# A change to a kernel

A Trainium2 kernel in raw Bass. Each change is traced through the code before it is run; then its result is given, and at the end why.

## The inputs

From the reference program:

~~~python
kernel_name = 'mk_seq_postln_d2_jaxref_r8_ebc5c9'
~~~

The reference program's inputs, by name, type and shape:

~~~text
L0_attn_x: float32 [16, 256, 128]
L0_attn_W_in: float32 [256, 128]
L0_attn_b_in: float32 [256]
L0_attn_conv_w: float32 [256, 1, 4]
L0_attn_conv_b: float32 [256]
L0_attn_W_x: float32 [64, 256]
L0_attn_b_x: float32 [64]
L0_attn_W_dt: float32 [64, 256]
L0_attn_b_dt: float32 [64]
L0_attn_A_log: float32 [64]
L0_attn_D_mat: float32 [64, 256]
L0_attn_W_out: float32 [128, 256]
L0_attn_b_out: float32 [128]
L0_ffn_router_gate: float32 [8, 128]
L0_ffn_w_gate: float32 [8, 512, 128]
L0_ffn_router_up: float32 [8, 128]
L0_ffn_w_up: float32 [8, 512, 128]
L0_ffn_router_down: float32 [8, 512]
L0_ffn_w_down: float32 [8, 128, 512]
L1_attn_ln_gamma: float32 [128]
L1_attn_ln_beta: float32 [128]
L1_attn_W_in: float32 [512, 128]
L1_attn_conv_w: float32 [256, 1, 4]
L1_attn_conv_b: float32 [256]
L1_attn_W_out: float32 [128, 256]
L1_attn_A: float32 [16, 16]
L1_attn_Bm: float32 [16, 256]
L1_attn_Cm: float32 [16, 256]
L1_ffn_Wqkv: float32 [6, 128, 3072]
L1_ffn_q_scale: float32 [6, 64]
L1_ffn_k_scale: float32 [6, 64]
L1_ffn_Wo: float32 [6, 1024, 128]
L1_ffn_ln_g: float32 [6, 128]
L1_ffn_ln_b: float32 [6, 128]
L1_ffn_W1: float32 [6, 128, 682]
L1_ffn_b1: float32 [6, 682]
L1_ffn_W2: float32 [6, 341, 128]
L1_ffn_b2: float32 [6, 128]
~~~

## The kernel

This version passes the check below. Parts that the changes do not touch are left out, as marked.

~~~python
from contextlib import ExitStack
import numpy as np
import concourse.bass as bass
from concourse import mybir
F32 = mybir.dt.float32
BF16 = mybir.dt.bfloat16
I32 = mybir.dt.int32
U32 = mybir.dt.uint32
ALU = mybir.AluOpType
ACT = mybir.ActivationFunctionType
AX = mybir.AxisListType
NSEQ, L, D, P = 16, 256, 128, 128
T = L // P
DI = 256
CI = DI // P
TAPS = 4
S0, S1 = 64, 16
NE, FI = 8, 512
CF = FI // P
# ... lines 20 to 23 left out
HALF = D // 2
HC = 3
EPS = 1e-5
ROUNDS = 3
RS = 1 + 4 * ROUNDS
VRS = 3 + 3 * ROUNDS
MAGIC = float(0x5F3759DF)
class Steps:
    def __init__(self, ctx, nc, name, steps):
        self.sem = ctx.enter_context(nc.semaphore(name))
        self.index, k = {}, 0
        for s in steps.split():
            s, _, m = s.partition("*")
            k += int(m or 1)
            self.index[s] = k
        self.per = k
    def passed(self, n):
        return n * self.per
    def at(self, step, n, back=0):
        return n * self.per + (self.index[step] - back)
def later(n):
    return not isinstance(n, int) or n > 0
def each_sequence(eng, body):
    body(0)
    with eng.Fori(1, NSEQ) as s:
        body(s)
def at_rest(eng):
    eng.nop(nofuse=True)
def newton_rsqrt(eng, st, n, step, y, var, h, t):
    def own(k):
        count = st.at(step, n, RS - k)
        if not isinstance(count, int) or count > 0:
            eng.wait_ge(st.sem, count)
            at_rest(eng)
    own(0)
    eng.tensor_scalar(h, var, -0.5, 0.0, ALU.mult, ALU.add).then_inc(st.sem, 1)
    for r in range(ROUNDS):
        if r:
            own(1 + 4 * r)
        eng.tensor_tensor(t, y, y, ALU.mult).then_inc(st.sem, 1)
        own(2 + 4 * r)
        eng.tensor_tensor(t, t, h, ALU.mult).then_inc(st.sem, 1)
        own(3 + 4 * r)
        eng.tensor_scalar(t, t, 1.0, 1.5, ALU.mult, ALU.add).then_inc(st.sem, 1)
        own(4 + 4 * r)
        eng.tensor_tensor(y, y, t, ALU.mult).then_inc(st.sem, 1)
def vector_rsqrt(v, st, n, step, y, var, h, t):
    def own(k):
        v.wait_ge(st.sem, st.at(step, n, VRS - k))
    own(0)
    v.tensor_scalar(y.bitcast(I32), var.bitcast(I32), 1, None, ALU.logical_shift_right).then_inc(st.sem, 1)
    v.tensor_scalar(h, var, -0.5, None, ALU.mult).then_inc(st.sem, 1)
    own(1)
    v.tensor_scalar(y.bitcast(I32), y.bitcast(I32), -1.0, MAGIC, ALU.mult, ALU.add).then_inc(st.sem, 1)
    for r in range(ROUNDS):
        own(3 + 3 * r)
        v.tensor_tensor(t, y, y, ALU.mult).then_inc(st.sem, 1)
        own(4 + 3 * r)
        v.tensor_tensor(t, t, h, ALU.mult).then_inc(st.sem, 1)
        own(5 + 3 * r)
        v.scalar_tensor_tensor(y, t, 1.5, y, ALU.add, ALU.mult).then_inc(st.sem, 1)
def layernorm_stats(v, st, n, src, stats, mv, step_in):
    for t in range(T):
        v.bn_stats(stats[:, t, :], src(t)).then_inc(st.sem, 1)
    v.wait_ge(st.sem, st.at(step_in + "bn", n))
    at_rest(v)
    for t in range(T):
        v.bn_aggr(mv[:, t, :], stats[:, t, :]).then_inc(st.sem, 1)
def rsqrt_seed(v, st, n, pre, var, bits):
    v.tensor_scalar(bits, var, 1, None, ALU.logical_shift_right).then_inc(st.sem, 1)
    v.wait_ge(st.sem, st.at(pre + "sh", n))
    v.tensor_scalar(bits, bits, -1.0, MAGIC, ALU.mult, ALU.add).then_inc(st.sem, 1)
def program(nc, I, out):
    top = ExitStack()
    with top:
        X = top.enter_context(nc.sbuf_tensor("X", [P, NSEQ, T, D], F32))
        ident = top.enter_context(nc.sbuf_tensor("ident", [P, P], F32))
        ssm_phase(nc, I, X, ident)
        moe_phase(nc, I, X, ident)
        ssm2_phase(nc, I, X, ident)
        transformer_phase(nc, I, X, ident, out)
def tools(nc):
    ctx = ExitStack()
    def sb(name, shape, dt=F32):
        return ctx.enter_context(nc.sbuf_tensor(name, shape, dt))
    def ps(name, shape, dt=F32):
        return ctx.enter_context(nc.psum_tensor(name, shape, dt))
# ... lines 111 to 288 stand in the diff
        wg = sb("b_wg", [P, NE, FI])
        wu = sb("b_wu", [P, NE, FI])
        wd = sb("b_wd", [P, CF, NE * D])
        rgu = sb("b_rgu", [P, 2 * NE])
        rd = sb("b_rd", [P, CF, NE])
        iota = sb("b_iota", [P, NE])
        xst = [sb(f"b_xst{i}", [P, L]) for i in range(2)]
        xT = sb("b_xT", [P, L])
        lg = sb("b_lg", [P, 3 * T, NE])
        mx = sb("b_mx", [P, 3 * T, 8])
        ix = sb("b_ix", [P, 3 * T, 8], U32)
        ixf = sb("b_ixf", [P, 3 * T, 8])
        df = sb("b_df", [P, 3 * T])
        ex = sb("b_ex", [P, 3 * T])
        sm = sb("b_sm", [P, 3 * T])
        pr = sb("b_pr", [P, 2, 3 * T])
        oh = sb("b_oh", [P, 3 * T, NE])
        o2 = sb("b_o2", [P, 3 * T, NE])
        cb = sb("b_cb", [P, 3 * T, NE])
        xc = sb("b_xc", [P, T, 2 * NE, D])
        xcT = [sb(f"b_xcT{i}", [P, 2 * NE, L]) for i in range(2)]
        sig = sb("b_sig", [P, CF * L])
        it = sb("b_it", [P, CF, L])
        acc = sb("b_acc", [P, T, D])
        stats = sb("b_stats", [P, T, 6])
        mv = sb("b_mv", [P, T, 2])
        ve = sb("b_ve", [P, T])
        y = sb("b_y", [P, T])
        h = sb("b_h", [P, T])
        tt = sb("b_t", [P, T])
        pg = ps("b_pg", [P, CF * L])
        pu = ps("b_pu", [P, CF * L])
        pd = ps("b_pd", [P, NE * D])
        pm = [ps("b_pm0", [P, 512]), ps("b_pm1", [P, 512])]
        pdown = [pg, pd]
        loaded = ctx.enter_context(nc.semaphore("b_loaded"))
        route = "mx*{0} ix*{0} xf df sm p0 p1 oh*{0} o2*{0} cb"
        pr_ = Steps(ctx, nc, "b_pe_r", f"xt lg ct*{2 * NE}")
        vr = Steps(ctx, nc, "b_dve_r", "lc " + route.format(2 * T) + f" xc*{T * 2 * NE}")
        ar = Steps(ctx, nc, "b_act_r", f"xT ex ctc*{2 * NE}")
        gr = Steps(ctx, nc, "b_pool_r", "st")
        pm_ = Steps(ctx, nc, "b_pe_m", "g*2 u ld d0 d1")
        vm = Steps(ctx, nc, "b_dve_m", "gu lc " + route.format(T) + f" acc0*{NE} acc1*{NE} bn*2 ag*2 ve nw*{VRS} out*2")
        am_ = Steps(ctx, nc, "b_act_m", "sig*2 ex")
        LOADS = 6
        block = ctx.enter_context(nc.Block())
        def passes(run, eng):
            run((0, 0), None)
            run((1, 1), (0, 0))
            with eng.Fori(0, (NSEQ - 2) // 2) as i:
                for p in range(2):
                    n = 2 * i + (2 + p)
                    run((n, p), (n - 1, 1 - p))
            run(None, (NSEQ - 1, 1))
        @block.sync
        def _(e):
            for dst, src in [(rgu[:, :], I["b_rgu"]), (iota[:, :], I["iota"]), (rd[:, :, :], I["b_rd"]),
                             (wg[:, :, :], I["b_wg"]), (wu[:, :, :], I["b_wu"]), (wd[:, :, :], I["b_wd"])]:
                e.dma_start(dst, src).then_inc(loaded, 16)
        @block.gpsimd
        def _(e):
            def run(R, M):
                if R:
                    n, p = R
                    if not isinstance(n, int) or n >= 2:
                        e.wait_ge(vm.sem, vm.at("acc1", n - 2))
                        at_rest(e)
                    e.tensor_copy(xst[p][:, :], X[:, n, :, :].rearrange("p t d -> p (t d)")).then_inc(gr.sem, 1)
            passes(run, e)
        @block.vector
        def _(e):
            e.wait_ge(loaded, 16 * LOADS)
            def top2(st, act, n, a, b):
                e.wait_ge(st.sem, st.at("lc", n))
                at_rest(e)
# ... lines 364 to 366 left out
                at_rest(e)
# ... lines 368 to 371 left out
                e.tensor_tensor(df[:, a:b], mx[:, a:b, 1], mx[:, a:b, 0], ALU.subtract).then_inc(st.sem, 1)
                e.wait_ge(act.sem, act.at("ex", n))
                e.tensor_scalar(sm[:, a:b], ex[:, a:b], 1.0, None, ALU.add).then_inc(st.sem, 1)
                e.wait_ge(st.sem, st.at("sm", n))
                e.reciprocal(pr[:, 0, a:b], sm[:, a:b]).then_inc(st.sem, 1)
                e.wait_ge(st.sem, st.at("p0", n))
                e.tensor_tensor(pr[:, 1, a:b], pr[:, 0, a:b], ex[:, a:b], ALU.mult).then_inc(st.sem, 1)
                e.wait_ge(st.sem, st.at("p1", n))
                for j in range(a, b):
                    e.tensor_scalar(oh[:, j, :], iota[:, :], ixf[:, j, 0:1], pr[:, 0, j:j + 1], ALU.is_equal, ALU.mult)\
                        .then_inc(st.sem, 1)
                for j in range(a, b):
                    e.tensor_scalar(o2[:, j, :], iota[:, :], ixf[:, j, 1:2], pr[:, 1, j:j + 1], ALU.is_equal, ALU.mult)\
                        .then_inc(st.sem, 1)
                e.wait_ge(st.sem, st.at("o2", n))
                e.tensor_tensor(cb[:, a:b, :], oh[:, a:b, :], o2[:, a:b, :], ALU.add).then_inc(st.sem, 1)
                e.wait_ge(st.sem, st.at("cb", n))
            def run(R, M):
                if R:
                    n, p = R
                    e.wait_ge(pr_.sem, pr_.at("lg", n))
                    e.tensor_copy(lg[:, 0:2 * T, :], pm[1][:, 0:2 * T * NE].rearrange("p (j n) -> p j n", n=NE))\
                        .then_inc(vr.sem, 1)
                    top2(vr, ar, n, 0, 2 * T)
                    for x in range(2 * NE):
                        for t in range(T):
                            j = 2 * t + x // NE
                            e.tensor_scalar(xc[:, t, x, :], xst[p][:, t * D:(t + 1) * D], cb[:, j, x % NE:x % NE + 1],
                                            None, ALU.mult).then_inc(vr.sem, 1)
                if M:
# ... lines 402 to 404 left out
                    e.tensor_tensor(it[:, :, :].rearrange("p c l -> p (c l)"), pu[:, :], sig[:, :], ALU.mult).then_inc(vm.sem, 1)
# ... lines 406 to 409 left out
                    for t in range(T):
                        e.wait_ge(pm_.sem, pm_.at(f"d{t}", m))
                        for x in range(NE):
                            if x:
                                e.wait_ge(vm.sem, vm.at(f"acc{t}", m, NE - x))
                            e.scalar_tensor_tensor(acc[:, t, :], pdown[t][:, x * D:(x + 1) * D], cb[:, 2 * T + t, x:x + 1],
                                                   acc[:, t, :] if x else xst[p][:, t * D:(t + 1) * D],
                                                   ALU.mult, ALU.add).then_inc(vm.sem, 1)
                    e.wait_ge(vm.sem, vm.at("acc1", m))
                    layernorm_stats(e, vm, m, lambda t: acc[:, t, :], stats, mv, "")
                    e.wait_ge(vm.sem, vm.at("ag", m))
                    e.tensor_scalar(ve[:, :], mv[:, :, 1], EPS, None, ALU.add).then_inc(vm.sem, 1)
                    vector_rsqrt(e, vm, m, "nw", y[:, :], ve[:, :], h[:, :], tt[:, :])
                    e.wait_ge(vm.sem, vm.at("nw", m))
                    for t in range(T):
                        e.tensor_scalar(X[:, m, t, :], acc[:, t, :], mv[:, t, 0:1], y[:, t:t + 1], ALU.subtract, ALU.mult)\
# ... lines 426 to 428 left out
        def _(e):
            def run(R, M):
                if R:
                    n, p = R
                    e.wait_ge(pr_.sem, pr_.at("xt", n))
                    e.activation(xT[:, :], pm[0][:, 0:L], ACT.Copy).then_inc(ar.sem, 1)
                    e.wait_ge(vr.sem, vr.at("df", n))
                    e.activation(ex[:, 0:2 * T], df[:, 0:2 * T], ACT.Exp).then_inc(ar.sem, 1)
                if M:
                    m, q = M
                    for j in range(2):
                        e.wait_ge(pm_.sem, pm_.at("g", m, 1 - j))
                        if j == 0 and later(m):
                            e.wait_ge(vm.sem, vm.at("gu", m - 1))
                        e.activation(sig[:, j * 512:(j + 1) * 512], pg[:, j * 512:(j + 1) * 512], ACT.Silu).then_inc(am_.sem, 1)
                if R:
                    for x in range(2 * NE):
                        e.wait_ge(pr_.sem, pr_.at("ct", n, 2 * NE - 1 - x))
                        e.activation(xcT[p][:, x, :], pm[x % 2][:, 0:L], ACT.Copy).then_inc(ar.sem, 1)
                if M:
                    e.wait_ge(vm.sem, vm.at("df", m))
                    e.activation(ex[:, 2 * T:3 * T], df[:, 2 * T:3 * T], ACT.Exp).then_inc(am_.sem, 1)
            passes(run, e)
        @block.tensor
        def _(e):
            e.wait_ge(loaded, 16 * LOADS)
            def run(R, M):
                def r_xt():
                    if R:
                        n, p = R
                        e.wait_ge(gr.sem, gr.at("st", n))
                        if later(n):
                            e.wait_ge(ar.sem, ar.at("ctc", n - 1))
                        for t in range(T):
                            m = e.transpose(pm[0][:, t * P:(t + 1) * P], xst[p][:, t * P:(t + 1) * P], ident[:, :])
# ... lines 464 to 474 left out
                def r_ct(a, b):
                    if R:
                        n, p = R
                        for x in range(a, b):
                            e.wait_ge(vr.sem, vr.at("xc", n, T * (2 * NE - 1 - x)))
                            if x >= 2:
                                e.wait_ge(ar.sem, ar.at("ctc", n, 2 * NE + 1 - x))
                            for t in range(T):
                                m = e.transpose(pm[x % 2][:, t * P:(t + 1) * P], xc[:, t, x, :], ident[:, :])
                            m.then_inc(pr_.sem, 1)
                def m_experts(r, a, b):
                    if M:
                        m, p = M
                        w, o = ((wg, pg), (wu, pu))[r]
                        if a == 0:
                            if r == 0:
                                e.wait_ge(ar.sem, ar.at("ctc", m))
                                if later(m):
                                    e.wait_ge(vm.sem, vm.at("acc0", m - 1))
                            elif later(m):
# ... lines 495 to 512 left out
                def m_down(t):
                    if M:
                        m, p = M
                        if t and later(m):
# ... lines 517 to 538 left out
def ssm2_phase(nc, I, X, ident):
    ctx, sb, ps = tools(nc)
    NK = 8
    with ctx:
# ... lines 543 to 547 left out
        wot = sb("c_wot", [P, CI, D])
# ... lines 549 to 559 left out
        res = sb("c_res", [P, T, D])
        stats = sb("c_stats", [P, T, 6])
        mv = sb("c_mv", [P, 2, T, 2])
        ve = sb("c_ve", [P, 2, T])
        y = sb("c_y", [P, 2, T])
        h = sb("c_h", [P, T])
        tt = sb("c_t", [P, T])
        px = ps("c_px", [P, 512])
        pc = ps("c_pc", [P, CI, L])
        pz = ps("c_pz", [P, CI, L])
# ... lines 570 to 572 left out
        loaded = ctx.enter_context(nc.semaphore("c_loaded"))
        vset = ctx.enter_context(nc.semaphore("c_vset"))
        pset = ctx.enter_context(nc.semaphore("c_pset"))
        gset = ctx.enter_context(nc.semaphore("c_gset"))
        pe = Steps(ctx, nc, "c_pe", f"xt v conv z dbl*{NK} k y")
        va = Steps(ctx, nc, "c_va", f"Ibn*2 Iag*2 Ive Ish Isd xh*2 v0 hd*{NK} ad*{NK} kc ky res bn*2 ag*2 ve sh sd out*2"
                   .replace(f"hd*{NK} ad*{NK}", " ".join(f"hd{k} ad{k}" for k in range(NK))))
        aa = Steps(ctx, nc, "c_aa", "xn sg*2 sz")
        ga = Steps(ctx, nc, "c_ga", f"Irs*{RS} rs*{RS}")
        LOADS = 9
        block = ctx.enter_context(nc.Block())
        @block.sync
        def _(e):
            for dst, src in [(winT[:, :], I["c_winT"]), (winu[:, :, :], I["c_winu"]),
# ... lines 587 to 589 left out
                e.dma_start(dst, src).then_inc(loaded, 16)
        @block.gpsimd
        def _(e):
            e.memset(xn[:, 0:TAPS - 1], 0.0).then_inc(gset, 1)
            def sequence(s):
                e.wait_ge(va.sem, va.at("Isd", s))
                at_rest(e)
                newton_rsqrt(e, ga, s, "Irs", y[:, 0, :], ve[:, 0, :], h[:, :], tt[:, :])
                e.wait_ge(va.sem, va.at("sd", s))
                e.wait_ge(ga.sem, ga.at("Irs", s))
                at_rest(e)
                newton_rsqrt(e, ga, s, "rs", y[:, 1, :], ve[:, 1, :], h[:, :], tt[:, :])
            each_sequence(e, sequence)
        @block.vector
        def _(e):
            e.wait_ge(loaded, 16 * LOADS)
            for k in range(TAPS):
                e.tensor_tensor(wc[:, k, :], winT[:, 0:DI], cwb[:, k, :], ALU.mult).then_inc(vset, 1)
            e.wait_ge(pset, 1)
            e.tensor_copy(bw[:, :], po[:, 0:S1]).then_inc(vset, 1)
            for k in range(1, NK):
                e.wait_ge(pset, k + 1)
                e.tensor_copy(am[:, k, :, :], pst[0][:, 0:2 * S1].rearrange("p (a b) -> p a b", a=2)).then_inc(vset, 1)
            e.wait_ge(vset, TAPS + NK)
            def sequence(s):
                layernorm_stats(e, va, s, lambda t: X[:, s, t, :], stats, mv[:, 0, :, :], "I")
                e.wait_ge(va.sem, va.at("Iag", s))
                e.tensor_scalar(ve[:, 0, :], mv[:, 0, :, 1], EPS, None, ALU.add).then_inc(va.sem, 1)
                e.wait_ge(va.sem, va.at("Ive", s))
                rsqrt_seed(e, va, s, "I", ve[:, 0, :].bitcast(I32), y[:, 0, :].bitcast(I32))
                e.wait_ge(ga.sem, ga.at("Irs", s))
                for t in range(T):
                    e.tensor_scalar(xh[:, t, :], X[:, s, t, :], mv[:, 0, t, 0:1], y[:, 0, t:t + 1], ALU.subtract, ALU.mult)\
                        .then_inc(va.sem, 1)
                e.wait_ge(pe.sem, pe.at("v", s))
                e.tensor_copy(st[0][:, :], po[0:S1, 0:L]).then_inc(va.sem, 1)
                for k in range(NK):
                    a, b, d = st[k % 2], st[(k + 1) % 2], 1 << k
                    e.wait_ge(va.sem, va.at(f"ad{k - 1}" if k else "v0", s))
                    e.tensor_copy(b[:, 0:d], a[:, 0:d]).then_inc(va.sem, 1)
                    e.wait_ge(pe.sem, pe.at("dbl", s, NK - 1 - k))
                    e.tensor_tensor(b[:, d:L], pst[k % 2][:, 0:L - d], a[:, d:L], ALU.add).then_inc(va.sem, 1)
                e.wait_ge(aa.sem, aa.at("sg", s))
                e.wait_ge(pe.sem, pe.at("k", s))
                e.tensor_tensor(yT[:, :, :], pk[:, :, :], sg[:, :, :], ALU.add).then_inc(va.sem, 1)
                e.wait_ge(va.sem, va.at("kc", s))
                e.wait_ge(aa.sem, aa.at("sz", s))
                e.tensor_tensor(yT[:, :, :], yT[:, :, :], sz[:, :, :], ALU.mult).then_inc(va.sem, 1)
                e.wait_ge(pe.sem, pe.at("y", s))
                e.scalar_tensor_tensor(res[:, :, :], X[:, s, :, :], 2.0, po[:, 0:L].rearrange("p (t d) -> p t d", t=T),
                                       ALU.mult, ALU.add).then_inc(va.sem, 1)
                e.wait_ge(va.sem, va.at("res", s))
                layernorm_stats(e, va, s, lambda t: res[:, t, :], stats, mv[:, 1, :, :], "")
                e.wait_ge(va.sem, va.at("ag", s))
                e.tensor_scalar(ve[:, 1, :], mv[:, 1, :, 1], EPS, None, ALU.add).then_inc(va.sem, 1)
                e.wait_ge(va.sem, va.at("ve", s))
                rsqrt_seed(e, va, s, "", ve[:, 1, :].bitcast(I32), y[:, 1, :].bitcast(I32))
                e.wait_ge(ga.sem, ga.at("rs", s))
                for t in range(T):
                    e.tensor_scalar(X[:, s, t, :], res[:, t, :], mv[:, 1, t, 0:1], y[:, 1, t:t + 1], ALU.subtract, ALU.mult)\
                        .then_inc(va.sem, 1)
            each_sequence(e, sequence)
        @block.scalar
        def _(e):
            e.wait_ge(loaded, 16 * LOADS)
            e.wait_ge(gset, 1)
            def sequence(s):
                e.wait_ge(pe.sem, pe.at("xt", s))
                e.activation(xn[:, TAPS - 1:], px[:, 0:L], ACT.Identity, bias=gb[:, 1:2], scale=gb[:, 0:1]).then_inc(aa.sem, 1)
                e.wait_ge(pe.sem, pe.at("conv", s))
                for c in range(CI):
                    e.activation(sg[:, c, :], pc[:, c, :], ACT.Silu, bias=cvb[:, c:c + 1]).then_inc(aa.sem, 1)
                e.wait_ge(pe.sem, pe.at("z", s))
                e.activation(sz[:, :, :], pz[:, :, :], ACT.Sigmoid).then_inc(aa.sem, 1)
            each_sequence(e, sequence)
        @block.tensor
        def _(e):
            e.wait_ge(loaded, 16 * LOADS)
# ... lines 668 to 670 left out
            for k in range(1, NK):
                if k > 1:
                    e.wait_ge(vset, TAPS + k)
                e.matmul(pst[0][:, 0:S1], am[:, k - 1, 1, :], am[:, k - 1, 0, :], start=True, stop=True)
                e.matmul(pst[0][:, S1:2 * S1], am[:, k - 1, 0, :], am[:, k - 1, 1, :], start=True, stop=True).then_inc(pset, 1)
            e.wait_ge(vset, TAPS + NK)
            def sequence(s):
                e.wait_ge(va.sem, va.at("xh", s))
                for t in range(T):
                    m = e.transpose(px[:, t * P:(t + 1) * P], xh[:, t, :], ident[:, :])
                m.then_inc(pe.sem, 1)
                e.wait_ge(aa.sem, aa.at("xn", s))
                e.matmul(po[0:S1, 0:L], bw[:, :], xn[:, TAPS - 1:], start=True, stop=True).then_inc(pe.sem, 1)
                for c in range(CI):
                    for k in range(TAPS):
                        m = e.matmul(pc[:, c, :], wc[:, k, c * P:(c + 1) * P], xn[:, k:k + L], start=k == 0, stop=k == TAPS - 1)
                m.then_inc(pe.sem, 1)
                for c in range(CI):
                    m = e.matmul(pz[:, c, :], winT[:, DI + c * P:DI + (c + 1) * P], xn[:, TAPS - 1:], start=True, stop=True)
                m.then_inc(pe.sem, 1)
                for k in range(NK):
                    e.wait_ge(va.sem, va.at(f"ad{k - 1}" if k else "v0", s))
                    at_rest(e)
                    e.matmul(pst[k % 2][:, 0:L - (1 << k)], am[:, k, 1, :], st[k % 2][:, 0:L - (1 << k)], start=True, stop=True)\
                        .then_inc(pe.sem, 1)
                e.wait_ge(va.sem, va.at(f"ad{NK - 1}", s))
                for c in range(CI):
                    m = e.matmul(pk[:, c, :], cm[:, c * P:(c + 1) * P], st[NK % 2][:, :], start=True, stop=True)
                m.then_inc(pe.sem, 1)
                e.wait_ge(va.sem, va.at("ky", s))
                for t in range(T):
                    for c in range(CI):
                        m = e.matmul(po[:, t * P:(t + 1) * P], yT[:, c, t * P:(t + 1) * P], wot[:, c, :], start=c == 0, stop=c == CI - 1)
                m.then_inc(pe.sem, 1)
            each_sequence(e, sequence)
def transformer_phase(nc, I, X, ident, out):
    ctx, sb, ps = tools(nc)
    ORDER = [1, 3, 5, 7, 0, 2, 4, 6]
    N = HEADS * HD
    with ctx:
# ... lines 711 to 717 left out
        ones = sb("ones", [1, P])
# ... lines 719 to 745 left out
        stats = sb("stats", [P, T, 6])
        mv = sb("mv", [P, T, 2])
        ve = sb("ve", [P, T])
# ... lines 749 to 765 left out
        sem = {k: ctx.enter_context(nc.semaphore(k)) for k in
# ... lines 767 to 773 left out
        va = Steps(ctx, nc, "dve_a", "rd0 rd1 mn0 r0sh r0sd qn0 cs0 sn0*2 qn1 cs1 sn1*2 rd2 rd3 mn1 r1sh r1sd "
                   "qn2 cs2 sn2*2 qn3 cs3 sn3*2")
        ga = Steps(ctx, nc, "pool_a", f"st rt0*{RS} ad0 ad1 rt1*{RS} ad2 ad3")
        pb = Steps(ctx, nc, "pe_b", "s0 pt0 s1 pv0 pt1 s2 pv1 pt2 s3 pv2 pt3 pv3 wo")
# ... lines 778 to 818 left out
        def _(e):
            for dst, src in [(tab[:, :, :, :], I["tab"]), (mask[:, :], I["mask"]), (ones[:, :], I["ones"])]:
                e.dma_start(dst, src).then_inc(sem["const_loaded"], 16)
            def load(l, which):
                if which == "a":
                    e.dma_start(rows[:, :, :], I["rows"][l, :, :, :].to_broadcast([P, 4, HD])).then_inc(sem["rows_loaded"], 16)
                    e.dma_start(wqkv[:, :], I["wqkv"][l, :, :]).then_inc(sem["wqkv_loaded"], 16)
                elif which == "b":
                    e.dma_start(wo[:, :, :], I["wo"][l, :, :, :]).then_inc(sem["wo_loaded"], 16)
                else:
                    e.dma_start(w1[:, :, :], I["w1"][l, :, :, :]).then_inc(sem["mlp_loaded"], 16)
                    e.dma_start(w2[:, :, :], I["w2"][l, :, :, :]).then_inc(sem["mlp_loaded"], 16)
                    e.dma_start(vec[:, :], I["vec"][l, :, :]).then_inc(sem["mlp_loaded"], 16)
                    e.dma_start(b2[:, :], I["b2"][l, :, :]).then_inc(sem["mlp_loaded"], 16)
            def run(A, B, C, nxt):
# ... lines 834 to 838 left out
                if B and B[3] is not None:
                    if later(B[0]):
                        e.wait_ge(pb.sem, pb.at("wo", B[0] - 1))
# ... lines 842 to 846 left out
                if A:
                    n, s, par, l = A
                    if not layer0["now"] or not isinstance(n, int) or n >= 2:
                        e.wait_ge(pb.sem, pb.at("pv3", n - 2))
# ... lines 851 to 857 left out
            e.wait_ge(sem["end_v"], 4 + 3 * NSEQ * T)
            e.dma_start(out, X[:, :, :, :]).then_inc(sem["stored"], 16)
            e.wait_ge(sem["stored"], 16)
        @block.gpsimd
        def _(e):
# ... lines 863 to 867 left out
            def run(A, B, C, nxt):
                if A:
                    n, s, par, l = A
                    if later(n):
                        e.wait_ge(pa.sem, pa.at("xt", n - 1))
                    at_rest(e)
                    e.tensor_copy(xin[:, :], X[:, s, :, :].rearrange("p t d -> p (t d)")).then_inc(ga.sem, 1)
                if C:
                    n, s, par, l = C
                    e.wait_ge(vb.sem, vb.at("xa", n))
                    if later(n):
                        e.wait_ge(pc.sem, pc.at("xt", n - 1))
                    at_rest(e)
                    e.tensor_copy(yin[:, :], X[:, s, :, :].rearrange("p t d -> p (t d)")).then_inc(gc.sem, 1)
                def add(u):
                    if A:
# ... lines 884 to 886 left out
                        e.tensor_tensor(rot[u % 2][:, :], rot[u % 2][:, :], m2[u % 2][:, :, :].rearrange("p h d -> p (h d)"),
                                        ALU.add).then_inc(ga.sem, 1)
                def roots(t):
                    if A:
                        n = A[0]
                        e.wait_ge(va.sem, va.at(f"r{t}sd", n))
# ... lines 893 to 895 left out
                if C:
                    e.wait_ge(vc.sem, vc.at("sd", C[0]))
# ... lines 898 to 905 left out
            e.wait_ge(sem["end_v"], 4 + 2 * NSEQ * T)
# ... lines 907 to 992 left out
                        e.wait_ge(vc.sem, vc.at("ag", c))
                        e.tensor_scalar(ve[:, :], mv[:, :, 1], EPS, None, ALU.add).then_inc(vc.sem, 1)
                        e.wait_ge(vc.sem, vc.at("ve", c))
# ... lines 996 to 998 left out
                        e.wait_ge(gc.sem, gc.at("rs", C[0]))
# ... lines 1000 to 1040 left out
            e.wait_ge(vc.sem, vc.at("add", DEPTH * NSEQ - 1))
# ... lines 1042 to 1114 left out
                    e.wait_ge(pc.sem, pc.at("xt", C[0]))
# ... lines 1116 to 1144 left out
                    e.wait_ge(pa.sem, pa.at("xt", nxt[0]))
# ... lines 1146 to 1235 left out
                        e.wait_ge(vb.sem, vb.at("xa", b - 1))
# ... lines 1237 to 1271 left out
                        e.wait_ge(vc.sem, vc.at("add", c - 1))
# ... lines 1273 to 1279 left out
                    e.wait_ge(sc.sem, sc.at("sh", c))
# ... lines 1281 to 1412 left out
def kernel(**inputs):
# ... lines 1414 to 1417 left out
    I = {k: nc.dram_tensor("in_" + k, v.shape, mybir.dt.from_np(v.dtype), kind="ExternalInput").ap() for k, v in arrays.items()}
# ... lines 1419 to 1422 left out
~~~

## The check

Each version is built for the chip and then run in the instruction-level simulator with its race detector on. The run must end, and the outputs must be finite and agree with the reference within bounds. A version can fail by a data race, a semaphore race, a deadlock, NaN or inf, wrong values, a read of memory that it has not written, or a refusal by the build. The simulator fills memory that was never written with NaN and refuses most reads of bytes that still belong to an earlier tile. The race detector takes semaphore waits and drains, with what follows from them, as order. Queue order serves between TensorE's matmuls and transposes, except in the row-tile case below; on another engine it does not order a compute instruction's write after an earlier compute instruction's read, whatever the distance. It also counts as data races, when nothing orders them, two engines on one PSUM bank and 32-partition quadrant, reads included; two matmuls from different row tiles of one tiling mode into one bank and quadrant; and two Pool instructions in which different Q7 cores both read or both write the same 16 partitions, the cores being counted from each operand's start partition. A wait on an engine's compute instruction covers its earlier compute instructions. Most reads of SBUF or PSUM bytes last written under another tensor's name are refused, padding included.

## Change 1, to the kernel above

~~~diff
--- before.py
+++ after.py
@@ -111,178 +111,234 @@
     return ctx, sb, ps
 def ssm_phase(nc, I, X, ident):
     ctx, sb, ps = tools(nc)
+    NP = NSEQ // 2
+    GS = NSEQ // 2
     with ctx:
         win = sb("a_win", [P, CI, D])
         wxd = sb("a_wxd", [P, CI, 2 * S0])
         cw = sb("a_cw", [P, CI, TAPS])
         bias_in = sb("a_bias_in", [P, CI, 2])
-        svec = sb("a_svec", [S0, 3])
+        svec = sb("a_svec", [P, 3])
         dmt = sb("a_dmt", [P, CI, S0])
         wot = sb("a_wot", [P, CI, D])
-        bout = sb("a_bout", [1, D])
+        bout = sb("a_bout", [P, D])
         ind = sb("a_ind", [TAPS + 1, L])
-        ones = sb("a_ones", [1, P])
         scaled = sb("a_scaled", [P, CI, TAPS, 2 * S0])
         bsc = sb("a_bsc", [P, CI, TAPS + 1])
         fused = sb("a_fused", [P, TAPS, 2 * S0])
         beta = sb("a_beta", [TAPS + 1, 2 * S0])
-        wzo = sb("a_wzo", [S0, D])
-        aneg = sb("a_aneg", [S0, 2])
-        ealog = sb("a_ealog", [S0, 1])
-        xst = sb("a_xst", [P, 2, L])
-        xpad = sb("a_xpad", [P, 2, TAPS - 1 + L])
-        pre = sb("a_pre", [S0, 4, L])
-        dt_ = sb("a_dt", [S0, L])
-        dA = sb("a_dA", [S0, L])
-        wx = sb("a_wx", [S0, L])
-        om = sb("a_om", [S0, L])
-        dbx = sb("a_dbx", [S0, L])
-        z = sb("a_z", [S0, 2, L])
-        res = sb("a_res", [P, T, D])
-        stats = sb("a_stats", [P, T, 6])
-        mv = sb("a_mv", [P, T, 2])
-        ve = sb("a_ve", [P, T])
-        y = sb("a_y", [P, T])
-        h = sb("a_h", [P, T])
-        tt = sb("a_t", [P, T])
-        pf = ps("a_pf", [P, 512])
-        pb = ps("a_pb", [TAPS + 1, 512])
-        px = ps("a_px", [P, 512])
-        pu = ps("a_pu", [S0, 512])
-        pz = ps("a_pz", [P, 512])
+        const = sb("a_const", [P, 2, L])
+        wzo = sb("a_wzo", [P, D])
+        ealog = sb("a_ealog", [P, 3])
+        xpad = [sb(f"a_xpad{i}", [P, 2, TAPS - 1 + L]) for i in range(2)]
+        pre = [sb(f"a_pre{i}", [P, 4, L]) for i in range(2)]
+        dA = [sb(f"a_dA{i}", [P, L]) for i in range(2)]
+        ux = [sb(f"a_ux{i}", [P, L]) for i in range(2)]
+        om = [sb(f"a_om{i}", [P, L]) for i in range(2)]
+        z = [sb(f"a_z{i}", [P, L]) for i in range(2)]
+        res = sb("a_res", [P, NSEQ, T, D])
+        stats = sb("a_stats", [P, NSEQ * T, 6])
+        mv = sb("a_mv", [P, NSEQ * T, 2])
+        ve = sb("a_ve", [P, NSEQ * T])
+        y = sb("a_y", [P, NSEQ * T])
+        h = sb("a_h", [P, GS * T])
+        tt = sb("a_t", [P, GS * T])
+        px = [ps(f"a_px{i}", [P, 2, L]) for i in range(2)]
+        pu = [ps(f"a_pu{i}", [P, 2, L]) for i in range(2)]
+        pz = [[ps(f"a_pz{i}{q}", [P, 512]) for q in range(2)] for i in range(2)]
         loaded = ctx.enter_context(nc.semaphore("a_loaded"))
         xl = ctx.enter_context(nc.semaphore("a_xl"))
         pset = ctx.enter_context(nc.semaphore("a_pset"))
         vset = ctx.enter_context(nc.semaphore("a_vset"))
         aset = ctx.enter_context(nc.semaphore("a_aset"))
         gset = ctx.enter_context(nc.semaphore("a_gset"))
-        pe = Steps(ctx, nc, "a_pe", "xt u y")
-        va = Steps(ctx, nc, "a_va", "pre rel wx om dbx scan res bn*2 ag*2 ve sh sd out*2")
-        aa = Steps(ctx, nc, "a_aa", "xpad abs exp ln dA")
-        ga = Steps(ctx, nc, "a_ga", f"stage rs*{RS}")
-        LOADS = 11
+        biased = ctx.enter_context(nc.semaphore("a_biased"))
+        pt = Steps(ctx, nc, "a_pe_t", "xt")
+        pu_ = Steps(ctx, nc, "a_pe_u", "u")
+        py = Steps(ctx, nc, "a_pe_y", "y")
+        xa = Steps(ctx, nc, "a_act_x", "xpad")
+        aa = Steps(ctx, nc, "a_act", "abs exp ln dA")
+        va = Steps(ctx, nc, "a_dve", "pre ux dt om dbx scan")
+        vr = Steps(ctx, nc, "a_dve_r", "res*2 bn*4 ag*4")
+        vn = Steps(ctx, nc, "a_dve_n", f"ve rs*{VRS} out*{GS * T}")
+        LOADS = 12
+        PREP = CI * (TAPS + 2)
         block = ctx.enter_context(nc.Block())
         @block.sync
         def _(e):
+            e.dma_start(X[:, 0:4, :, :], I["x"][:, 0:4, :, :]).then_inc(xl, 16)
             for dst, src in [(ident[:, :], I["ident"]), (win[:, :, :], I["a_win"]), (wxd[:, :, :], I["a_wxd"]),
-                             (cw[:, :, :], I["a_cw"]), (bias_in[:, :, :], I["a_bias_in"]), (svec[:, :], I["a_svec"]),
-                             (dmt[:, :, :], I["a_dmt"]), (wot[:, :, :], I["a_wot"]), (bout[:, :], I["a_bout"]),
-                             (ind[:, :], I["ind"]), (ones[:, :], I["ones"])]:
+                             (cw[:, :, :], I["a_cw"]), (bias_in[:, :, :], I["a_bias_in"]),
+                             (svec[0:S0, :], I["a_svec"]), (svec[S0:P, :], I["a_svec"]),
+                             (dmt[:, :, :], I["a_dmt"]), (wot[:, :, :], I["a_wot"]),
+                             (bout[:, :], I["a_bout"].to_broadcast([P, D])), (ind[:, :], I["ind"])]:
                 e.dma_start(dst, src).then_inc(loaded, 16)
-            e.dma_start(X[:, :, :, :], I["x"]).then_inc(xl, 16)
+            for s in range(4, NSEQ, 4):
+                e.dma_start(X[:, s:s + 4, :, :], I["x"][:, s:s + 4, :, :]).then_inc(xl, 16)
         @block.gpsimd
         def _(e):
-            e.memset(xpad[:, :, 0:TAPS - 1], 0.0).then_inc(gset, 1)
-            e.wait_ge(xl, 16)
-            def sequence(s):
-                if later(s):
-                    e.wait_ge(pe.sem, pe.passed(s))
-                at_rest(e)
-                e.tensor_copy(xst[:, 0, :], X[:, s, :, :].rearrange("p t d -> p (t d)")).then_inc(ga.sem, 1)
-                e.wait_ge(va.sem, va.at("sd", s))
-                at_rest(e)
-                newton_rsqrt(e, ga, s, "rs", y[:, :], ve[:, :], h[:, :], tt[:, :])
-            each_sequence(e, sequence)
+            for i in range(2):
+                e.memset(xpad[i][:, :, 0:TAPS - 1], 0.0).then_inc(gset, 1)
+            e.wait_ge(loaded, 16 * (LOADS - 1))
+            for s in range(NSEQ):
+                e.wait_ge(xl, 16 * (s // 4 + 1))
+                e.tensor_tensor(res[:, s, :, :], X[:, s, :, :], bout[:, :].unsqueeze(1).to_broadcast([P, T, D]), ALU.add)\
+                    .then_inc(biased, 1)
         @block.vector
         def _(e):
-            e.wait_ge(loaded, 16 * LOADS)
+            e.wait_ge(loaded, 16 * (LOADS - 1))
             for c in range(CI):
                 for k in range(TAPS):
                     e.tensor_scalar(scaled[:, c, k, :], wxd[:, c, :], cw[:, c, k:k + 1], None, ALU.mult).then_inc(vset, 1)
                 e.tensor_scalar(bsc[:, c, 0:TAPS], cw[:, c, :], bias_in[:, c, 0:1], None, ALU.mult).then_inc(vset, 1)
                 e.tensor_copy(bsc[:, c, TAPS:TAPS + 1], bias_in[:, c, 1:2]).then_inc(vset, 1)
             e.wait_ge(pset, 1)
-            e.tensor_copy(fused[:, :, :], pf[:, :].rearrange("p (k m) -> p k m", k=TAPS)).then_inc(vset, 1)
-            e.tensor_copy(beta[:, :], pb[:, 0:2 * S0]).then_inc(vset, 1)
+            e.tensor_copy(fused[:, :, :], pz[0][0][:, :].rearrange("p (k m) -> p k m", k=TAPS)).then_inc(vset, 1)
+            e.tensor_copy(beta[:, :], pz[0][1][0:TAPS + 1, 0:2 * S0]).then_inc(vset, 1)
+            e.tensor_copy(wzo[:, :], pz[1][0][:, 0:D]).then_inc(vset, 1)
+            e.wait_ge(aset, 1)
+            e.tensor_scalar(ealog[:, 1:2], ealog[:, 0:1], -1.0, None, ALU.mult).then_inc(vset, 1)
+            e.reciprocal(ealog[:, 2:3], ealog[:, 0:1]).then_inc(vset, 1)
             e.wait_ge(pset, 2)
-            e.tensor_copy(wzo[:, :], pf[0:S0, 0:D]).then_inc(vset, 1)
-            e.wait_ge(aset, 1)
-            e.tensor_scalar(aneg[:, 0:1], ealog[:, :], -1.0, None, ALU.mult).then_inc(vset, 1)
-            e.wait_ge(vset, CI * (TAPS + 2) + 4)
-            e.reciprocal(aneg[:, 1:2], aneg[:, 0:1]).then_inc(vset, 1)
-            e.wait_ge(vset, CI * (TAPS + 2) + 5)
-            def sequence(s):
-                e.wait_ge(pe.sem, pe.at("u", s))
-                if later(s):
-                    e.wait_ge(aa.sem, aa.passed(s))
-                e.tensor_scalar(pre[:, 0, :], pu[:, 0:L], svec[:, 0:1], None, ALU.add).then_inc(va.sem, 1)
-                e.wait_ge(aa.sem, aa.at("ln", s))
-                e.scalar_tensor_tensor(dt_[:, :], pre[:, 0, :], 0.0, pre[:, 3, :], ALU.max, ALU.add).then_inc(va.sem, 1)
-                e.tensor_scalar(wx[:, :], pu[:, L:2 * L], svec[:, 1:2], aneg[:, 1:2], ALU.add, ALU.mult).then_inc(va.sem, 1)
-                e.wait_ge(aa.sem, aa.at("dA", s))
-                e.tensor_scalar(om[:, :], dA[:, :], -1.0, 1.0, ALU.mult, ALU.add).then_inc(va.sem, 1)
-                e.wait_ge(va.sem, va.at("om", s))
-                e.tensor_tensor(dbx[:, :], om[:, :], wx[:, :], ALU.mult).then_inc(va.sem, 1)
-                e.wait_ge(va.sem, va.at("dbx", s))
-                e.tensor_tensor_scan(z[:, 0, :], dA[:, :], dbx[:, :], 0.0, ALU.mult, ALU.add).then_inc(va.sem, 1)
-                e.wait_ge(pe.sem, pe.at("y", s))
-                e.tensor_tensor(res[:, :, :], X[:, s, :, :], pz[:, 0:L].rearrange("p (t d) -> p t d", t=T), ALU.add)\
-                    .then_inc(va.sem, 1)
-                e.wait_ge(va.sem, va.at("res", s))
-                layernorm_stats(e, va, s, lambda t: res[:, t, :], stats, mv, "")
-                e.wait_ge(va.sem, va.at("ag", s))
-                e.tensor_scalar(ve[:, :], mv[:, :, 1], EPS, None, ALU.add).then_inc(va.sem, 1)
-                e.wait_ge(va.sem, va.at("ve", s))
-                rsqrt_seed(e, va, s, "", ve[:, :].bitcast(I32), y[:, :].bitcast(I32))
-                e.wait_ge(ga.sem, ga.at("rs", s))
-                for t in range(T):
-                    e.tensor_scalar(X[:, s, t, :], res[:, t, :], mv[:, t, 0:1], y[:, t:t + 1], ALU.subtract, ALU.mult)\
-                        .then_inc(va.sem, 1)
-            each_sequence(e, sequence)
+            for a in range(2):
+                e.tensor_scalar(const[:, a, :], pz[1][1][:, a * L:(a + 1) * L], svec[:, a:a + 1], None, ALU.add).then_inc(vset, 1)
+            e.wait_ge(vset, PREP + 7)
+            def state(p):
+                i = p % 2
+                e.wait_ge(pu_.sem, pu_.at("u", p))
+                if p >= 2:
+                    e.wait_ge(aa.sem, aa.at("abs", p - 2))
+                e.tensor_tensor(pre[i][:, 0, :], pu[i][:, 0, :], const[:, 0, :], ALU.add).then_inc(va.sem, 1)
+                e.tensor_tensor(ux[i][:, :], pu[i][:, 1, :], const[:, 1, :], ALU.add).then_inc(va.sem, 1)
+            def scan(p):
+                i = p % 2
+                e.wait_ge(aa.sem, aa.at("ln", p))
+                e.scalar_tensor_tensor(pre[i][:, 0, :], pre[i][:, 0, :], 0.0, pre[i][:, 3, :], ALU.max, ALU.add).then_inc(va.sem, 1)
+                e.wait_ge(aa.sem, aa.at("dA", p))
+                e.tensor_scalar(om[i][:, :], dA[i][:, :], -1.0, ealog[:, 2:3], ALU.add, ALU.mult).then_inc(va.sem, 1)
+                e.wait_ge(va.sem, va.at("om", p))
+                e.tensor_tensor(ux[i][:, :], ux[i][:, :], om[i][:, :], ALU.mult).then_inc(va.sem, 1)
+                e.wait_ge(va.sem, va.at("dbx", p))
+                if p >= 2:
+                    e.wait_ge(py.sem, py.at("y", p - 2))
+                e.tensor_tensor_scan(z[i][:, :], dA[i][:, :], ux[i][:, :], 0.0, ALU.mult, ALU.add).then_inc(va.sem, 1)
+            def finish(p):
+                i = p % 2
+                e.wait_ge(biased, 2 * p + 2)
+                e.wait_ge(py.sem, py.at("y", p))
+                for q in range(2):
+                    s = 2 * p + q
+                    e.tensor_tensor(res[:, s, :, :], res[:, s, :, :], pz[i][q][:, 0:L].rearrange("p (t d) -> p t d", t=T), ALU.add)\
+                        .then_inc(vr.sem, 1)
+                for q in range(2):
+                    e.wait_ge(vr.sem, vr.at("res", p, 1 - q))
+                    for t in range(T):
+                        s = 2 * p + q
+                        e.bn_stats(stats[:, s * T + t, :], res[:, s, t, :]).then_inc(vr.sem, 1)
+                e.wait_ge(vr.sem, vr.at("bn", p))
+                for j in range(2 * T):
+                    e.bn_aggr(mv[:, 2 * T * p + j, :], stats[:, 2 * T * p + j, :]).then_inc(vr.sem, 1)
+            def normal(g):
+                a, b = g * GS * T, (g + 1) * GS * T
+                e.wait_ge(vr.sem, vr.at("ag", (g + 1) * GS // 2 - 1))
+                e.tensor_scalar(ve[:, a:b], mv[:, a:b, 1], EPS, None, ALU.add).then_inc(vn.sem, 1)
+                vector_rsqrt(e, vn, g, "rs", y[:, a:b], ve[:, a:b], h[:, :], tt[:, :])
+                e.wait_ge(vn.sem, vn.at("rs", g))
+                for j in range(a, b):
+                    e.tensor_scalar(X[:, j // T, j % T, :], res[:, j // T, j % T, :], mv[:, j, 0:1], y[:, j:j + 1],
+                                    ALU.subtract, ALU.mult).then_inc(vn.sem, 1)
+            for p in range(NP):
+                state(p)
+                if p:
+                    finish(p - 1)
+                scan(p)
+                if p == NP // 2:
+                    e.wait_ge(pt.sem, pt.at("xt", NP - 1) if NP // 2 + 1 >= NP else pt.at("xt", NP // 2))
+                    normal(0)
+            finish(NP - 1)
+            normal(1)
         @block.scalar
         def _(e):
-            e.wait_ge(loaded, 16 * LOADS)
-            e.activation(ealog[:, :], svec[:, 2:3], ACT.Exp).then_inc(aset, 1)
-            e.wait_ge(gset, 1)
-            e.wait_ge(vset, CI * (TAPS + 2) + 5)
-            def sequence(s):
-                e.wait_ge(pe.sem, pe.at("xt", s))
-                e.activation(xpad[:, 0, TAPS - 1:], px[:, 0:L], ACT.Copy).then_inc(aa.sem, 1)
-                e.wait_ge(va.sem, va.at("pre", s))
-                e.activation(pre[:, 1, :], pre[:, 0, :], ACT.Abs).then_inc(aa.sem, 1)
-                e.wait_ge(aa.sem, aa.at("abs", s))
-                e.activation(pre[:, 2, :], pre[:, 1, :], ACT.Exp, scale=-1.0).then_inc(aa.sem, 1)
-                e.wait_ge(aa.sem, aa.at("exp", s))
-                e.activation(pre[:, 3, :], pre[:, 2, :], ACT.Ln, bias=1.0).then_inc(aa.sem, 1)
-                e.wait_ge(va.sem, va.at("rel", s))
-                e.activation(dA[:, :], dt_[:, :], ACT.Exp, scale=aneg[:, 0:1]).then_inc(aa.sem, 1)
-            each_sequence(e, sequence)
+            e.preload_act_table_set("natural_log_exp_and_others")
+            e.wait_ge(loaded, 16 * (LOADS - 1))
+            e.activation(ealog[:, 0:1], svec[:, 2:3], ACT.Exp).then_inc(aset, 1)
+            e.wait_ge(gset, 2)
+            e.wait_ge(vset, PREP + 7)
+            def padded(p):
+                e.wait_ge(pt.sem, pt.at("xt", p))
+                if p >= 2:
+                    e.wait_ge(pu_.sem, pu_.at("u", p - 2))
+                e.activation(xpad[p % 2][:, :, TAPS - 1:], px[p % 2][:, :, :], ACT.Copy).then_inc(xa.sem, 1)
+            padded(0)
+            for p in range(NP):
+                i = p % 2
+                if p + 1 < NP:
+                    padded(p + 1)
+                e.wait_ge(va.sem, va.at("pre", p))
+                e.activation(pre[i][:, 1, :], pre[i][:, 0, :], ACT.Abs).then_inc(aa.sem, 1)
+                e.wait_ge(aa.sem, aa.at("abs", p))
+                e.activation(pre[i][:, 2, :], pre[i][:, 1, :], ACT.Exp, scale=-1.0).then_inc(aa.sem, 1)
+                e.wait_ge(aa.sem, aa.at("exp", p))
+                e.activation(pre[i][:, 3, :], pre[i][:, 2, :], ACT.Ln, bias=1.0).then_inc(aa.sem, 1)
+                e.wait_ge(va.sem, va.at("dt", p))
+                if p >= 2:
+                    e.wait_ge(va.sem, va.at("scan", p - 2))
+                e.activation(dA[i][:, :], pre[i][:, 0, :], ACT.Exp, scale=ealog[:, 1:2]).then_inc(aa.sem, 1)
         @block.tensor
         def _(e):
-            e.wait_ge(loaded, 16 * LOADS)
-            e.wait_ge(vset, CI * (TAPS + 2))
+            e.wait_ge(loaded, 16 * (LOADS - 1))
+            e.wait_ge(vset, PREP)
             for k in range(TAPS):
                 for c in range(CI):
-                    e.matmul(pf[:, k * P:(k + 1) * P], win[:, c, :], scaled[:, c, k, :], start=c == 0, stop=c == CI - 1)
+                    e.matmul(pz[0][0][:, k * P:(k + 1) * P], win[:, c, :], scaled[:, c, k, :], start=c == 0, stop=c == CI - 1)
             for c in range(CI):
-                m = e.matmul(pb[:, 0:2 * S0], bsc[:, c, :], wxd[:, c, :], start=c == 0, stop=c == CI - 1)
+                e.matmul(pz[0][1][0:TAPS + 1, 0:2 * S0], bsc[:, c, :], wxd[:, c, :], start=c == 0, stop=c == CI - 1)
+            for q in range(2):
+                for c in range(CI):
+                    m = e.matmul(pz[1][0][q * S0:(q + 1) * S0, 0:D], dmt[:, c, :], wot[:, c, :], start=c == 0, stop=c == CI - 1)
             m.then_inc(pset, 1)
-            e.wait_ge(vset, CI * (TAPS + 2) + 2)
-            for c in range(CI):
-                m = e.matmul(pf[0:S0, 0:D], dmt[:, c, :], wot[:, c, :], start=c == 0, stop=c == CI - 1)
+            e.wait_ge(vset, PREP + 2)
+            for a in range(2):
+                for q in range(2):
+                    m = e.matmul(pz[1][1][q * S0:(q + 1) * S0, a * L:(a + 1) * L], beta[:, a * S0:(a + 1) * S0], ind[:, :],
+                                 start=True, stop=True)
             m.then_inc(pset, 1)
-            e.wait_ge(vset, CI * (TAPS + 2) + 3)
-            def sequence(s):
-                e.wait_ge(ga.sem, ga.at("stage", s))
-                if later(s):
-                    e.wait_ge(aa.sem, aa.passed(s))
+            def flip(p):
+                e.wait_ge(xl, 16 * (p // 2 + 1))
+                if p >= 2:
+                    e.wait_ge(xa.sem, xa.at("xpad", p - 2))
+                for q in range(2):
+                    for t in range(T):
+                        m = e.transpose(px[p % 2][:, q, t * P:(t + 1) * P], X[:, 2 * p + q, t, :], ident[:, :])
+                m.then_inc(pt.sem, 1)
+            def project(p):
+                e.wait_ge(xa.sem, xa.at("xpad", p))
+                if p >= 2:
+                    e.wait_ge(va.sem, va.at("ux", p - 2))
+                for a in range(2):
+                    for k in range(TAPS):
+                        for q in range(2):
+                            m = e.matmul(pu[p % 2][q * S0:(q + 1) * S0, a, :], fused[:, k, a * S0:(a + 1) * S0],
+                                         xpad[p % 2][:, q, k:k + L], start=k == 0, stop=k == TAPS - 1)
+                m.then_inc(pu_.sem, 1)
+            def readout(p):
+                e.wait_ge(va.sem, va.at("scan", p))
+                if p >= 2:
+                    e.wait_ge(vr.sem, vr.at("res", p - 2))
                 for t in range(T):
-                    m = e.transpose(px[:, t * P:(t + 1) * P], xst[:, 0, t * P:(t + 1) * P], ident[:, :])
-                m.then_inc(pe.sem, 1)
-                e.wait_ge(aa.sem, aa.at("xpad", s))
-                for a in range(2):
-                    o = pu[:, a * L:(a + 1) * L]
-                    for k in range(TAPS):
-                        e.matmul(o, fused[:, k, a * S0:(a + 1) * S0], xpad[:, 0, k:k + L], start=k == 0, stop=False)
-                    m = e.matmul(o, beta[:, a * S0:(a + 1) * S0], ind[:, :], start=False, stop=True)
-                m.then_inc(pe.sem, 1)
-                e.wait_ge(va.sem, va.at("scan", s))
-                for t in range(T):
-                    o = pz[:, t * P:(t + 1) * P]
-                    e.matmul(o, z[:, 0, t * P:(t + 1) * P], wzo[:, :], start=True, stop=False)
-                    m = e.matmul(o, ones[:, :], bout[:, :], start=False, stop=True)
-                m.then_inc(pe.sem, 1)
-            each_sequence(e, sequence)
+                    for q in range(2):
+                        m = e.matmul(pz[p % 2][q][:, t * P:(t + 1) * P], z[p % 2][q * S0:(q + 1) * S0, t * P:(t + 1) * P],
+                                     wzo[q * S0:(q + 1) * S0, :], start=True, stop=True)
+                m.then_inc(py.sem, 1)
+            flip(0)
+            e.wait_ge(vset, PREP + 7)
+            for p in range(NP):
+                if p + 1 < NP:
+                    flip(p + 1)
+                project(p)
+                if p:
+                    readout(p - 1)
+            readout(NP - 1)
 def moe_phase(nc, I, X, ident):
     ctx, sb, ps = tools(nc)
     with ctx:
~~~

### Trace

1. Hunk contents, in the order of the diff.
   - Buffers: `svec`, `bout`, `wzo`, `ealog` become 128-partition tiles. `const` is added. `xpad`, `pre`, `dA`, `ux`, `om`, `z` become pairs. `res`, `stats`, `mv`, `ve`, `y` cover all 16 sequences.
   - PSUM: `px` x2, `pu` x2, `pz` x4.
   - Semaphores: new `biased`, and split Steps `pt`, `pu_`, `py`, `xa`, `aa`, `va`, `vr`, `vn`.
   - Sync: `X` arrives in four DMAs on `xl`, with eleven constants on `loaded`.
   - Pool: two memsets, then `res = X + bout`.
   - Vector: setup, `state`, `scan`, `finish`, `normal`.
   - Scalar: table preload, `padded`, chain of four activations.
   - Tensor: setup matmuls, `flip`, `project`, `readout`.

2. Loads. The list holds ident, win, wxd, cw, bias_in, two svec, dmt, wot, bout, ind: 11. `LOADS = 12`, and the waits use `16 * (LOADS - 1)` = 176 = 11 × 16. The total is needed in full, so it covers every constant. `svec` is written on 0:64 and 64:128, so all rows exist.

3. PSUM space: `[P, 2, L]` F32 is 2048 bytes, one bank; `[P, 512]` is one bank. 2 + 2 + 4 = 8 banks, exactly full. SBUF: `X` and `res` are 16 KiB each, `pre` 8 KiB, and the total stays far below 208 KiB.

4. Setup. `vset` reaches PREP = 12 after the scaling loop, then fused 13, beta 14, wzo 15, negation 16, reciprocal 17, const 18 and 19. Tensor waits PREP + 2 = 14 before reading `beta`. Everyone waits PREP + 7 = 19. While Vector reads `pz[1][0]`, Tensor writes `pz[1][1]`, another bank. Const reads follow `pset` 2. The reader of `ealog[:, 0:1]` follows `aset`. Closed.

5. Accumulation flags. In `project`, q alternates inside k, with both `start=k == 0`. Do the starts clear one another? The outputs are partitions 0:64 and 64:128; the Trainium skill's PSUM page makes clearing per bank and quadrant. The groups for a = 1 start after those for a = 0 have finished. Closed.

6. Row tiles in `readout`. `z[...][q * S0:...]` gives K = 64 at row 0 or 64. Both q write 128 partitions, which would collide in one bank, but the outputs are `pz[p % 2][q]`, one bank for each q. Closed.

7. Vector buffers. `state(p)` writes `ux[i]`, which the scan of p - 2 read. Is that ordered, given that the waits are only `u` of p and `abs` of p - 2? At p = 2, iteration 1 ran `finish(0)`, which waits `y` 0, and `readout(0)` waited `scan` 0. So it is ordered; likewise at p = 5 through `finish(3)`. `pre[i][:, 0, :]` was read by the dA activation at p - 2, and `scan(p - 2)` waited for `dA`. `om` closes the same way, and `z[i]` waits `y` of p - 2.

8. Scalar buffers. `pre` row 1 at p: exp of p - 2 was waited before ln. Row 2: `dt` of p - 2 implies ln of p - 2. Row 3: its reader is `dt`, waited for. `dA[i]` waits `scan` of p - 2. `xpad` waits `u` of p - 2, with the two memsets under `gset` 2. Closed.

9. PSUM reuse. `flip(p)` waits `xpad` p - 2 for `px`, `project(p)` waits `ux` p - 2 for `pu`, and `readout(p)` waits `res` p - 2 for `pz`. All are whole-step waits. Closed.

10. Counts. `vr` has 2 + 4 + 4 increments, matching `res*2 bn*4 ag*4`. `normal(0)` waits `ag` of pair 3, and `normal(1)` of pair 7. `vn` is 1 + 12 + 16 with GS*T = 16; VRS = 12 matches `vector_rsqrt`. The second use of `h`, `tt` follows the wait for `rs` 0.

11. Does `normal(0)` overwrite `X[0:8]` too early? It waits `xt` 4, covering flips 0 to 3. `finish(3)` waited `biased` 8, so Pool had read sequences 0 to 7. `normal(1)` follows `y` 7 and `biased` 16. Closed.

12. Algebra. The old product is (1 - dA) · u / (-e); the new one is (dA - 1) / e · u. They are equal. The beta term and output bias have moved to `const` and `res`. No value error appears.

13. Progress. Middle trip p = 3: Tensor runs flip(4) (needs xpad 2), project(3) (needs xpad 3, ux 1) and readout(2) (needs scan 2, res 0). Vector needs u 3, abs 1, then y 2, then ln 3. Scalar needs xt 4, u 2, then pre 3. No cycle. Last trip: no flip, and project(7) then readout(6), with readout(7) after the loop.

14. The `xl` stream. Sync issues `X[:, 0:4]` with `.then_inc(xl, 16)`, the constants, then three more DMAs for s = 4, 8, 12, each `.then_inc(xl, 16)`. Nothing waits between them. Consumers ask for intermediate totals: Pool `e.wait_ge(xl, 16 * (s // 4 + 1))` and Tensor `e.wait_ge(xl, 16 * (p // 2 + 1))`, thus 16, 32, 48, 64. Does 16 mean that the first quarter has landed?

15. The Trainium skill's DMA page says that each engine used posts its own +1, that completion is not FIFO for an issuing engine, and that two DMAs in flight on one semaphore let `sem >= 16(k+1)` pass before DMA k has landed; it asks for one semaphore per in-flight slot. Here the last three can be in flight together, so 32 can be met by 16 from the first, 15 from the second and 1 from the third. The wait for `loaded` at 176 does not help with the last three quarters, since that counter holds only the constants, which are issued before them. Value 48 is equally ambiguous; 64 is exact.

16. The removed version had one DMA on `xl` and a wait for 16, the full count. The change introduces the ambiguity. Its consequence is also an unordered read of `X` by Pool and by `flip(2)` against the DMA write. The first event is the wait itself, met by increments of different unordered DMAs, which the check names as a semaphore race.

17. `preload_act_table_set` is a builder call whose behaviour is not printed; no verdict rests on it. Pool's `res` add is SBUF only, with all operands starting at partition 0.

18. Weighing: the buffers, counts, banks and algebra close. The partial waits on `xl` stay open and exist on every schedule as unordered increments. The forecast is a semaphore race on `a_xl`, ahead of the data race on `X` that follows from it. The remaining doubt is whether the detector treats DMAs of one queue as completing in order.

Verdict before the run: it fails with a semaphore race (chance of passing: 17 in 100).

### Result

The version failed with a semaphore race.

~~~text
SemaphoreRace: Pool (I-81) waits for semaphore $101 a_xl >= 32, which can be met by SP (I-64) (incremented it to 32) and also by SP (I-66) (incremented it to 64): on hardware the wait may pass after either.
~~~

## Trying a fix

Steps 14 and 15 found it: Pool's `a_xl >= 32` is the wait that `16 * (s // 4 + 1)` makes for sequences 4 to 7; I-64 and I-66, likely the second and fourth quarter loads, raise the counter to 32 and 64. Each quarter needs its own semaphore, on Tensor's side too.

~~~diff
--- before.py
+++ after.py
@@ -148,5 +148,5 @@
         pz = [[ps(f"a_pz{i}{q}", [P, 512]) for q in range(2)] for i in range(2)]
         loaded = ctx.enter_context(nc.semaphore("a_loaded"))
-        xl = ctx.enter_context(nc.semaphore("a_xl"))
+        xl = [ctx.enter_context(nc.semaphore(f"a_xl{i}")) for i in range(NSEQ // 4)]
         pset = ctx.enter_context(nc.semaphore("a_pset"))
         vset = ctx.enter_context(nc.semaphore("a_vset"))
@@ -167,5 +167,5 @@
         @block.sync
         def _(e):
-            e.dma_start(X[:, 0:4, :, :], I["x"][:, 0:4, :, :]).then_inc(xl, 16)
+            e.dma_start(X[:, 0:4, :, :], I["x"][:, 0:4, :, :]).then_inc(xl[0], 16)
             for dst, src in [(ident[:, :], I["ident"]), (win[:, :, :], I["a_win"]), (wxd[:, :, :], I["a_wxd"]),
                              (cw[:, :, :], I["a_cw"]), (bias_in[:, :, :], I["a_bias_in"]),
@@ -175,5 +175,5 @@
                 e.dma_start(dst, src).then_inc(loaded, 16)
             for s in range(4, NSEQ, 4):
-                e.dma_start(X[:, s:s + 4, :, :], I["x"][:, s:s + 4, :, :]).then_inc(xl, 16)
+                e.dma_start(X[:, s:s + 4, :, :], I["x"][:, s:s + 4, :, :]).then_inc(xl[s // 4], 16)
         @block.gpsimd
         def _(e):
@@ -182,5 +182,5 @@
             e.wait_ge(loaded, 16 * (LOADS - 1))
             for s in range(NSEQ):
-                e.wait_ge(xl, 16 * (s // 4 + 1))
+                e.wait_ge(xl[s // 4], 16)
                 e.tensor_tensor(res[:, s, :, :], X[:, s, :, :], bout[:, :].unsqueeze(1).to_broadcast([P, T, D]), ALU.add)\
                     .then_inc(biased, 1)
@@ -305,5 +305,5 @@
             m.then_inc(pset, 1)
             def flip(p):
-                e.wait_ge(xl, 16 * (p // 2 + 1))
+                e.wait_ge(xl[p // 2], 16)
                 if p >= 2:
                     e.wait_ge(xa.sem, xa.at("xpad", p - 2))
~~~

Each of the four semaphores receives one DMA's 16, so every wait asks for a full, unambiguous count. Pool waits for all four in turn, and `biased` carries that order to Vector's writes of `X`. Three more semaphores are small against the 256 on the core, of which some are reserved. The other counts, PSUM banks and buffer reuses close when recounted; the remaining risk is a fault elsewhere in the large rewrite that the first message hid. Chance of passing: 86 in 100.

The patched version passed the check.

The run confirms the cure under the check; the patched version was not run on a chip. Each wait on an `xl` entry now asks for the full 16 of that entry's one load. No order is added among the four loads, so they may still be in flight together; the price is three more semaphores. The Pool and Tensor waits were changed together, so neither is proven alone. `loaded` needs no such mend: its waits take all eleven loads, 176.

## Why change 1 failed

A wait for at least a count races with an increment that it did not count when that increment can stand in for one that it counted and is ordered neither after the wait nor after the increments that were counted. Before the change these lines were protected by having a single X load, whose 16 was the full count.

The result could be wrong on a chip too, though none was run. The Trainium skill's DMA page has the engines finish independently, so Pool's add and the transposes could read stale X.

The trace in hindsight. The forecast was right, and for the real cause. Steps 14 and 15 decided it. The message names a wait for 32; Pool's waits for 16 come before it and were not reported.

The result settles the doubt in step 18: the detector does not take these DMAs issued from SP as completing in order. The unordered read of X in step 16 was not reported by itself; in the patched version each reader waits for the full 16 of the load that it reads. Step 17 left `preload_act_table_set` open, and the patched version passes with that call kept. One sentence of step 4 is false, without effect on the forecast: "Everyone waits PREP + 7 = 19" holds for Vector, Scalar and Tensor, but Pool never waits on `vset`; it reads only `X` and `bout`, and needs none of that setup. No step rested on left-out lines.

To carry over. When one load is split into several DMAs without waits between them, check that no reader waits for a partial total of a semaphore they share. A reader that needs one part before the rest is served by a semaphore for that part alone, waited to its full 16; a reader that waits for the total of all the loads, as with `loaded`, may keep the shared one.
